# A change to a kernel

A Trainium2 kernel in raw Bass. Each change is traced through the code before it is run; then its result is given, and at the end why.

## The inputs

From the reference program:

~~~python
kernel_name = 'mk_prb_d2_jaxref_r8_7497d0'
~~~

The reference program's inputs, by name, type and shape:

~~~text
L0_attn_x: float32 [1, 2048, 128]
L0_attn_wq: float32 [1024, 128]
L0_attn_w_kv_down: float32 [64, 128]
L0_attn_w_k_up: float32 [1024, 64]
L0_attn_w_v_up: float32 [1024, 64]
L0_attn_wo: float32 [128, 1024]
L0_ffn_weight: float32 [128, 128]
L0_ffn_ln_gamma: float32 [128]
L0_ffn_ln_beta: float32 [128]
L1_attn_q_weight: float32 [128, 16, 8]
L1_attn_v_weight: float32 [128, 16, 8]
L1_attn_out_w: float32 [128, 128]
L1_attn_out_b: float32 [128]
L1_ffn_cn_w1: float32 [128, 128]
L1_ffn_cn_b1: float32 [128]
L1_ffn_cn_w2: float32 [128, 64]
L1_ffn_cn_b2: float32 [64]
L1_ffn_cn_w3: float32 [64, 32]
L1_ffn_cn_b3: float32 [32]
L1_ffn_cn_w4: float32 [32, 1]
L1_ffn_cn_b4: float32 [1]
L1_ffn_gc_w1: float32 [128, 64]
L1_ffn_gc_b1: float32 [64]
L1_ffn_gc_w2: float32 [64, 32]
L1_ffn_gc_b2: float32 [32]
L1_ffn_gc_w3: float32 [32, 1]
L1_ffn_gc_b3: float32 [1]
L1_ffn_adaptive_range: float32 [1]
~~~

## The kernel

This version passes the check below. Parts that the changes do not touch are left out, as marked.

~~~python
from contextlib import ExitStack
import concourse.bass as bass
from concourse import mybir
F32 = mybir.dt.float32
BF16 = mybir.dt.bfloat16
F16 = mybir.dt.float16
I32 = mybir.dt.int32
ALU = mybir.AluOpType
ACT = mybir.ActivationFunctionType
AX = mybir.AxisListType
P = 128
S = 2048
D = 128
H = 16
HD = 64
L = 64
PAIRS = H // 2
CH = 512
NCH = S // CH
NT = S // P
UNITS = sum((4 * c + 4) // 2 for c in range(NCH))
LAG = 2
HIGH_LAG = 4
PBUF = 4
MSHIFT = 2048.0
NEG = -1.0e30
LN_EPS, FFN_EPS, EPS, QB = 1e-5, 1e-3, 1e-5, 128.0
UNIT = [(c, k) for c in range(NCH) for k in range(0, 4 * c + 4, 2)]
CHUNK_END = {u: c for u, (c, k) in enumerate(UNIT) if k == 4 * c + 2}
PIECES = [(t, k, min(CH, (t + 1) * P - k)) for t in range(NT) for k in range(0, (t + 1) * P, CH)]
MAXES = len(PIECES)
PER_SLOT = 2
AHEAD = 12
ROPES = 4 * NCH
ROPE_FIRST = 2
SLOTS = 2 * UNITS
CHUNK_MAXED = {max(p for p, (t, _, _) in enumerate(PIECES) if t // 4 == c): c for c in range(NCH)}
def works_of_slot(w, more):
    def pieces(w):
        e, p = divmod((w + AHEAD) * PER_SLOT, MAXES)
        return [(e, p + j) for j in range(PER_SLOT)] if e < 2 or more else []
    first, second, last = [], [], []
    for e, p in pieces(w - 1):
        if p in CHUNK_MAXED:
            first.append(("mrow", CHUNK_MAXED[p], e))
    for (e, p), place in zip(pieces(w), (first, second)):
        place.append(("max", p, e))
    if more and 0 <= w - ROPE_FIRST < ROPES:
        second.append(("rope", w - ROPE_FIRST, 2))
    for lag, kind in ((1, "sum"), (2, "out")):
        e, u = divmod(w - lag, UNITS)
        if e >= 0 and u in CHUNK_END:
            last.append((kind, CHUNK_END[u], e))
    if w == SLOTS - 1:
        last += [("sum", NCH - 1, 1), ("out", NCH - 1, 1)]
    return first, second, last
def plan(first, more):
    n, slots = first, []
    for w in range(SLOTS):
        places = []
        for place in works_of_slot(w, more):
            places.append([(*use, n + j) for j, use in enumerate(place)])
            n += len(place)
        slots.append(places)
    return slots, n
PROLOGUE = [("rope", r) for r in range(ROPES)]
for _p in range(AHEAD * PER_SLOT):
    PROLOGUE += [("max", _p)] + ([("mrow", CHUNK_MAXED[_p])] if _p in CHUNK_MAXED else [])
PROLOGUE.pop()
BODY, _end = plan(len(PROLOGUE), True)
PER_PAIR = _end - len(PROLOGUE)
assert PER_PAIR % 2 == 0
LAST, _ = plan(len(PROLOGUE), False)
def build(nc, x, wqT, wqpT, wkT, wkpT, wv, woT, mats, cols, rows, cosT, sinT, out):
    with ExitStack() as ctx:
        def sb(name, shape, dt=F32):
            return ctx.enter_context(nc.sbuf_tensor(name, shape, dt))
        def ps(name, shape):
            return ctx.enter_context(nc.psum_tensor(name, shape, F32))
        def sem(name):
            return ctx.enter_context(nc.semaphore(name))
        ST = ps("ST", [P, 2, 2, CH])
        WK = ps("WK", [P, 2, CH])
        OU = ps("OU", [P, CH])
        RS = ps("RS", [P, CH])
        X = sb("X", [P, NT, D])
        XN = sb("XN", [P, NT, D])
        ACC = sb("ACC", [P, NT, D])
        XNT = sb("XNT", [P, S])
        XH = sb("XH", [P, S], F16)
        XL = sb("XL", [P, S], F16)
        LT = sb("LT", [P, S], F16)
        LS = sb("LS", [P, NT, 2, L], F16)
        COS = sb("COS", [P, S])
        SIN = sb("SIN", [P, S])
        WQH = sb("WQH", [P, 2, H * HD], F16)
        WQL = sb("WQL", [P, 2, H * HD], F16)
        WKH = sb("WKH", [P, 2, H * HD], F16)
        WKL = sb("WKL", [P, 2, H * HD], F16)
        GG = sb("GG", [P, H * D])
        MA = sb("MA", [P, mats.shape[1]])
        CO = sb("CO", [P, cols.shape[1]])
        RW = sb("RW", [1, rows.shape[1]])
        QS = sb("QS", [P, 2, S], F16)
        QM = sb("QM", [HD + 1, 2, S], F16)
        KK = sb("KK", [P, 2, S], F16)
        KL = sb("KL", [HD + 1, 2, S], F16)
        SG = sb("SG", [P, 4, S], F16)
        RA = sb("RA", [P, 2, CH])
        RB = sb("RB", [P, 2, CH])
        PR = sb("PR", [P, PBUF, 2, CH])
        PL = sb("PL", [P, PBUF, 2, CH], F16)
        OS = sb("OS", [P, 2, CH])
        RSS = sb("RSS", [P, 2, CH])
        RL = sb("RL", [P, 2, 4])
        MP = sb("MP", [P, NT, 4])
        NM = sb("NM", [P, NT])
        MM = sb("MM", [P, 2, 4], F16)
        MT = sb("MT", [4, 2, P], F16)
        ST6 = sb("ST6", [P, NT, 6])
        MV = sb("MV", [P, NT, 2])
        SD = sb("SD", [P, NT])
        RD = sb("RD", [P, NT])
        AM = sb("AM", [P, 4])
        AMG = sb("AMG", [P, 4])
        EX = sb("EX", [P, 4])
        IV = sb("IV", [P, 4])
        SC = sb("SC", [P, 8])
        TC = sb("TC", [P, 16])
        ONE = sb("ONE", [P, 32], BF16)
        IDB = sb("IDB", [P, P], BF16)
        IDH = sb("IDH", [P, P], F16)
        MK = sb("MK", [P, 2, P], BF16)
        SEL = sb("SEL", [P, 1])
        EPSC = sb("EPSC", [P, 2])
        WT = sb("WT", [P, 2 * D])
        RAW = PR[:, :, :, :].rearrange("p b j n -> p (b j n)")
        WQ = RAW[:, 0:2 * H * HD].rearrange("p (a n) -> p a n", a=2)
        WKU = RAW[:, 2 * H * HD:4 * H * HD].rearrange("p (a n) -> p a n", a=2)
        WV = QS[0:HD, :, :].bitcast(F32).rearrange("p s n -> p (s n)").rearrange("p (h a l) -> p h a l", h=H, a=2)
        WO = KK[0:HD, :, :].bitcast(F32).rearrange("p s n -> p (s n)").rearrange("p (h m) -> p h m", h=H)
        Z = SG[:, 0:2, :].bitcast(F32).rearrange("p a n -> p (a n)").rearrange("p (t d) -> p t d", d=D)
        ZT = XNT
        PH = PR[:, :, :, :].bitcast(BF16).rearrange("p b j (n two) -> p b j n two", two=2)[:, :, :, :, 1]
        def mat(n, rows_=P, cols_=D):
            return MA[0:rows_, n * D:n * D + cols_]
# ... lines 147 to 154 left out
        xn_ready, xnt_ready = sem("xn_ready"), sem("xnt_ready")
        xt_copied = sem("xt_copied")
        split_ready, am_ready, amg_ready = sem("split_ready"), sem("am_ready"), sem("amg_ready")
        wd_ready = sem("wd_ready")
        latt_ready, latt_used = sem("latt_ready"), sem("latt_used")
        lats_ready, lats_used = sem("lats_ready"), sem("lats_used")
        gg_ready, gg_used = sem("gg_ready"), sem("gg_used")
        const_ready = sem("const_ready")
        z_ready, zt_ready, zt_copied = sem("z_ready"), sem("zt_ready"), sem("zt_copied")
        zmax_ready, zmaxg_ready, wf_ready = sem("zmax_ready"), sem("zmaxg_ready"), sem("wf_ready")
        ffn_ready = sem("ffn_ready")
        rope_ready, max_ready, mrow_ready = sem("rope_ready"), sem("max_ready"), sem("mrow_ready")
        sum_ready, out_ready = sem("sum_ready"), sem("out_ready")
        rope_copied, rope_product, rope_summed = sem("rope_copied"), sem("rope_product"), sem("rope_summed")
        high_ready, low_ready = sem("high_ready"), sem("low_ready")
        stacked = [sem("slot0_stacked"), sem("slot1_stacked")]
        piece_done, mneg_ready, mparts_ready = sem("piece_done"), sem("mneg_ready"), sem("mparts_ready")
        mt_copied, mrow_stacked = sem("mt_copied"), [sem("mrow_stacked0"), sem("mrow_stacked1")]
        scores_ready, probs_ready, low_probs = sem("scores_ready"), sem("probs_ready"), sem("low_probs")
        unit_summed, chunk_copied = sem("unit_summed"), sem("chunk_copied")
        rl_ready, acc_ready = sem("rl_ready"), sem("acc_ready")
        x1_stats, x1_std, x1n, x1t, x1t_copied = (sem("x1_stats"), sem("x1_std"), sem("x1n"), sem("x1t"),
                                                  sem("x1t_copied"))
        m1_ready, m1_copied = sem("m1_ready"), sem("m1_copied")
        gc_mm, gc_act, gc_done = sem("gc_mm"), sem("gc_act"), sem("gc_done")
        cn_mm, cn_act, cn_tw, cn_out = sem("cn_mm"), sem("cn_act"), sem("cn_twist"), sem("cn_out")
        y_ready, y_done, stored = sem("y_ready"), sem("y_done"), sem("stored")
        block = ctx.enter_context(nc.Block())
        def bank_of(n):
            return n % 2
        def bank_read(kind, a, e, i):
            if kind == "rope":
                return rope_copied, i * ROPES + a + 1
            if kind == "max":
                return piece_done, i * (2 * MAXES) + e * MAXES + a + 1
            chunks = i * (2 * NCH) + e * NCH + a
            if kind == "mrow":
                return mt_copied, chunks + 1
            return (rl_ready, chunks + 1) if kind == "sum" else (acc_ready, chunks + NCH + 1)
        @block.sync
        def _(sp):
            sp.dma_start(X[:, :, :], x.rearrange("(t p) d -> p t d", p=P)).then_inc(x_in, 16)
            sp.dma_start(MA[:, :], mats).then_inc(m_in, 16)
            sp.dma_start(CO[:, :], cols).then_inc(m_in, 16)
            sp.dma_start(RW[:, :], rows).then_inc(m_in, 16)
            sp.dma_start(WQ[:, 0, :], wqT).then_inc(w_in, 16)
            sp.dma_start(WQ[:, 1, :], wqpT).then_inc(w_in, 16)
            for half in range(2):
                sp.dma_start(WKU[half * L:half * L + L, 0, :], wkT).then_inc(w_in, 16)
                sp.dma_start(WKU[half * L:half * L + L, 1, :], wkpT).then_inc(w_in, 16)
            sp.dma_start(COS[:, :], cosT).then_inc(t_in, 16)
            sp.dma_start(SIN[:, :], sinT).then_inc(t_in, 16)
            for half in range(2):
                sp.dma_start(WV[:, :, half, :], wv.rearrange("(h d) l -> d h l", d=HD)).then_inc(g_in, 16)
            sp.dma_start(WO[:, :, :], woT.rearrange("(h d) m -> d h m", d=HD)).then_inc(g_in, 16)
            def stack(slot):
                q0 = slot * HD
                for dst, part in ((QS[0:HD, slot, :], 0), (QS[HD:P, slot, :], 1), (QM[0:HD, slot, :], 0),
                                  (KK[0:HD, slot, :], 2), (KK[HD:P, slot, :], 2), (KL[0:HD, slot, :], 3)):
                    sp.dma_start(dst, SG[q0:q0 + HD, part, :]).then_inc(stacked[slot], 16)
            def mrow(i, e, c):
                sp.wait_ge(mt_copied, i * (2 * NCH) + e * NCH + c + 1)
                sp.dma_start(QM[HD:HD + 1, e % 2, c * CH:(c + 1) * CH], MT[:, c % 2, :]).then_inc(mrow_stacked[c % 2], 16)
            sp.wait_ge(low_ready, 2 * NCH)
            sp.wait_ge(high_ready, 2 * NCH)
            stack(0)
            stack(1)
            mrow(0, 0, 0)
            mrow(0, 0, 1)
            def pair(i, more):
                for e, c in ((0, 2), (0, 3), (1, 0), (1, 1)):
                    mrow(i, e, c)
                if more:
                    sp.wait_ge(low_ready, i * (2 * NCH) + 4 * NCH)
                    sp.wait_ge(high_ready, i * (2 * NCH) + 4 * NCH)
                    sp.wait_ge(scores_ready, i * SLOTS + UNITS)
                    stack(0)
                for e, c in ((1, 2), (1, 3)) + (((2, 0), (2, 1)) if more else ()):
                    mrow(i, e, c)
                if more:
                    sp.wait_ge(scores_ready, i * SLOTS + SLOTS)
                    stack(1)
            with sp.Fori(0, PAIRS - 1) as i:
                pair(i, True)
            pair(PAIRS - 1, False)
            for c in range(NCH):
                sp.wait_ge(y_done, c + 1)
                sp.dma_start(out.rearrange("(t p) d -> p t d", p=P)[:, 4 * c:4 * c + 4, :],
                             X[:, 4 * c:4 * c + 4, :]).then_inc(stored, 16)
            sp.wait_ge(stored, 16 * NCH)
        @block.tensor
        def _(pe):
            def tile_T(src_tile, c, copied, n):
                bank = ST[:, c // 2, c % 2, :]
                for t in range(4):
                    mm = pe.transpose(bank[:, t * P:(t + 1) * P], src_tile(4 * c + t), mat(IDENT))
                mm.then_inc(n, 1)
            pe.wait_ge(m_in, 48)
            for c in range(NCH):
                pe.wait_ge(xn_ready, 4 * c + 4)
                tile_T(lambda t: XN[:, t, :], c, None, xnt_ready)
            pe.wait_ge(wd_ready, 1)
            for c in range(NCH):
                pe.wait_ge(xt_copied, c + 1)
                pe.wait_ge(split_ready, c + 1)
                pe.matmul(ST[:, c // 2, c % 2, :], WT[:, 0:P], XNT[:, c * CH:(c + 1) * CH],
                          start=True, stop=True).then_inc(latt_ready, 1)
            for g in range(2):
                for t in range(8):
                    mm = pe.matmul(WK[:, g, t * L:(t + 1) * L], XNT[:, (8 * g + t) * P:(8 * g + t + 1) * P],
                                   WT[:, 0:L], start=True, stop=True, skip_group_check=True)
                mm.then_inc(lats_ready, 1)
            pe.wait_ge(g_in, 48)
            for h in range(H):
                bank = (OU, RS)[h // 4 % 2]
                if h % 4 == 0 and h >= 8:
                    pe.wait_ge(gg_used, h // 4 - 1)
                mm = pe.matmul(bank[:, h % 4 * D:(h % 4 + 1) * D],
                               WV[:, h, :, :].rearrange("d a l -> d (a l)"), WO[:, h, :],
                               start=True, stop=True, skip_group_check=True)
                if h % 4 == 3:
                    mm.then_inc(gg_ready, 1)
            for c in range(NCH):
                pe.wait_ge(latt_used, c + 1)
                pe.wait_ge(z_ready, 4 * c + 4)
                tile_T(lambda t: Z[:, t, :], c, None, zt_ready)
            pe.wait_ge(wf_ready, 1)
            for c in range(NCH):
                pe.wait_ge(zt_copied, c + 1)
                for t in range(4):
                    mm = pe.matmul(ST[:, c // 2, c % 2, t * P:(t + 1) * P],
                                   ZT[:, (4 * c + t) * P:(4 * c + t + 1) * P], WT[:, P:2 * P],
                                   start=True, stop=True, skip_group_check=True)
                mm.then_inc(ffn_ready, 1)
            pe.wait_ge(acc_ready, NCH)
            pe.wait_ge(lats_used, 2)
            pe.wait_ge(gg_used, 4)
            pe.wait_ge(const_ready, 1)
            pe.sem_inc(unit_summed, PBUF)
            def rope(r, n, pair_):
                kind, c, swapped = r // (2 * NCH), r // 2 % NCH, r % 2
                bank = WK[:, bank_of(n), :]
                cs = slice(c * CH, (c + 1) * CH)
                def w(t):
                    return t[:, swapped, 0:P] if isinstance(pair_, int) and pair_ == 0 else t[:, swapped, bass.ds(pair_ * P, P)]
                if kind == 0:
                    pe.matmul(bank, w(WQH), XH[:, cs], start=True, stop=False)
                    pe.matmul(bank, w(WQH), XL[:, cs], start=False, stop=False)
                    mm = pe.matmul(bank, w(WQL), XH[:, cs], start=False, stop=True)
                else:
                    pe.matmul(bank, w(WKH), LT[:, cs], start=True, stop=False)
                    mm = pe.matmul(bank, w(WKL), LT[:, cs], start=False, stop=True)
                mm.then_inc(rope_ready, 1)
            def max_piece(p, n, slot):
                t, k, w = PIECES[p]
                bank = WK[:, bank_of(n), 0:w]
                diagonal = k + w == (t + 1) * P
                mm = pe.matmul(bank, QS[:, slot, t * P:(t + 1) * P], KK[:, slot, k:k + w],
                               start=True, stop=not diagonal)
                if diagonal:
                    mm = pe.matmul(WK[:, bank_of(n), w - P:w], IDB[:, :], MK[:, 0, :], start=False, stop=True)
                mm.then_inc(max_ready, 1)
            def mrow(c, n, chunks):
                pe.wait_ge(mparts_ready, chunks + 1)
                pe.transpose(WK[:, bank_of(n), :].bitcast(F16)[0:4, 0:P], MM[:, c % 2, :], IDH[:, :])\
                    .then_inc(mrow_ready, 1)
            def scores(g, j):
                slot, (c, k0) = g // UNITS % 2, UNIT[g % UNITS]
                for k in (k0 + j,):
                    n0 = max(0, k - 4 * c) * P
                    bank = ST[:, g % 2, j, n0:CH]
                    q = slice(c * CH + n0, (c + 1) * CH)
                    diagonal = k >= 4 * c
                    pe.matmul(bank, KK[:, slot, k * P:(k + 1) * P], QS[:, slot, q], start=True, stop=False)
                    mm = pe.matmul(bank, KL[:, slot, k * P:(k + 1) * P], QM[:, slot, q],
                                   start=False, stop=not diagonal)
                    if diagonal:
                        mm = pe.matmul(ST[:, g % 2, j, n0:n0 + P], IDB[:, :], MK[:, 1, :],
                                       start=False, stop=True)
                if j == 1:
                    mm.then_inc(scores_ready, 1)
            def values(g):
                c, k0 = UNIT[g % UNITS]
                b = g % PBUF
                n0 = [max(0, k0 + j - 4 * c) * P for j in range(2)]
                for j in range(2):
                    pe.matmul(OU[:, n0[j]:CH], LS[:, k0 + j, :, :].rearrange("p a l -> p (a l)"),
                              PH[:, b, j, n0[j]:CH], start=(k0 + j == 0), stop=False, skip_group_check=True)
                for j in range(2):
                    pe.matmul(OU[HD * j:HD * j + HD, n0[j]:CH], LS[:, k0 + j, 0, :], PL[:, b, j, n0[j]:CH],
                              start=False, stop=(k0 == 4 * c + 2), skip_group_check=True)
                for j in range(2):
                    row = 0 if c == 0 else 64 * j
                    for part, src in enumerate((PH, PL)):
                        mm = pe.matmul(RS[row + 32 * part:row + 32 * part + 32, n0[j]:CH], ONE[:, :],
                                       src[:, b, j, n0[j]:CH], start=(k0 == 0 and (j == 0 or c > 0)),
                                       stop=(k0 == 4 * c + 2), skip_group_check=True)
                mm.then_inc(unit_summed, 1)
            def sums(e, c, n):
                rows_ = HD if c == 0 else P
                for t in range(4):
                    mm = pe.matmul(WK[:, bank_of(n), t:t + 1], RSS[0:rows_, c % 2, t * P:(t + 1) * P],
                                   SEL[0:rows_, :], start=True, stop=True, skip_group_check=True)
                mm.then_inc(sum_ready, 1)
            def outs(e, c, n, i):
                g = (GG[:, bass.ds(i * (2 * D) + e * D, D)] if not isinstance(i, int)
                     else GG[:, (2 * i + e) * D:(2 * i + e + 1) * D])
                for t in range(4):
                    mm = pe.matmul(WK[:, bank_of(n), t * P:(t + 1) * P], OS[:, c % 2, t * P:(t + 1) * P], g,
                                   start=True, stop=True, skip_group_check=True)
                mm.then_inc(out_ready, 1)
            def pair(i, slots, more):
                units = i * SLOTS
                used = []
                def work(kind, a, e, n):
                    if len(used) < 2:
                        pe.wait_ge(acc_ready, i * (2 * NCH) + NCH)
                        pe.wait_ge(piece_done, i * (2 * MAXES) + AHEAD * PER_SLOT)
                    else:
                        pe.wait_ge(*bank_read(*used[-2], i))
                    used.append((kind, a, e))
                    if kind == "rope":
                        rope(a, n, i + 1)
                    elif kind == "mrow":
                        mrow(a, n, i * (2 * NCH) + e * NCH + a)
                    elif kind == "max":
                        if a == 0:
                            pe.wait_ge(stacked[e % 2], i * 96 + 96 * (e // 2 + 1))
                        max_piece(a, n, e % 2)
                    else:
                        pe.wait_ge(chunk_copied, i * (2 * NCH) + e * NCH + a + 1)
                        if kind == "sum":
                            sums(e, a, n)
                        else:
                            outs(e, a, n, i)
                for w, (first, second, last) in enumerate(slots):
                    e = w // UNITS
                    g = w + LAG
                    made = g < SLOTS or more
                    for use in first:
                        work(*use)
                    if made:
                        c, k0 = UNIT[g % UNITS]
                        if k0 == 0:
                            pe.wait_ge(mrow_stacked[c % 2], i * 64 + 32 * (g // UNITS) + 16 * (c // 2) + 16)
                        pe.wait_ge(probs_ready, units + g - 1)
                        scores(g, 0)
                    for use in second:
                        work(*use)
                    if made:
                        scores(g, 1)
                    c, k0 = UNIT[w % UNITS]
                    if w == 0:
                        pe.wait_ge(acc_ready, i * (2 * NCH) + NCH)
                    elif k0 == 0:
                        pe.wait_ge(chunk_copied, i * (2 * NCH) + e * NCH + c)
                    pe.wait_ge(low_probs, units + w + 1)
                    values(w)
                    for use in last:
                        work(*use)
            for n, (kind, a) in enumerate(PROLOGUE):
                if n >= 2:
                    was, b = PROLOGUE[n - 2]
                    pe.wait_ge({"rope": rope_product, "max": piece_done, "mrow": mt_copied}[was], b + 1)
                if kind == "rope":
                    rope(a, n, 0)
                elif kind == "max":
                    if a == 0:
                        pe.wait_ge(stacked[0], 96)
                    max_piece(a, n, 0)
                else:
                    mrow(a, n, a)
            pe.wait_ge(mrow_stacked[0], 16)
            for g in range(LAG):
                scores(g, 0)
                scores(g, 1)
            with pe.Fori(0, PAIRS - 1) as i:
                pair(i, BODY, True)
            pair(PAIRS - 1, LAST, False)
            pe.wait_ge(chunk_copied, H * NCH)
            pe.matmul(OU[:, 0:D], mat(V1), mat(Q1), start=True, stop=True).then_inc(m1_ready, 1)
            pe.wait_ge(m1_copied, 1)
            pe.matmul(OU[:, 0:D], WT[:, 0:D], mat(WO1T), start=True, stop=True).then_inc(m1_ready, 1)
            pe.wait_ge(m1_copied, 2)
            pe.matmul(OU[:, 0:D], mat(Q1T), WT[:, D:2 * D], start=True, stop=True).then_inc(m1_ready, 1)
            pe.wait_ge(probs_ready, H * UNITS)
            for c in range(NCH):
                pe.wait_ge(x1n, 4 * c + 4)
                tile_T(lambda t: XN[:, t, :], c, None, x1t)
            pe.wait_ge(gc_done, 1)
            pe.matmul(RS[0:64, 0:1], mat(GW1, P, 64), TC[:, 4:5], start=True, stop=True).then_inc(gc_mm, 1)
            pe.wait_ge(gc_act, 1)
            pe.matmul(RS[0:32, 0:1], mat(GW2, 64, 32), TC[0:64, 5:6], start=True, stop=True).then_inc(gc_mm, 1)
            pe.wait_ge(gc_act, 2)
            pe.matmul(RS[:, 0:1], mat(GW3, 32, P), TC[0:32, 6:7], start=True, stop=True).then_inc(gc_mm, 1)
            pe.wait_ge(gc_act, 3)
            for cyc in range(3):
                for c in range(NCH):
                    n = cyc * NCH + c
                    cs = slice(c * CH, (c + 1) * CH)
                    bank, twist = ST[:, c // 2, c % 2, :], WK[:, c % 2, :]
                    if cyc == 0:
                        pe.wait_ge(x1t_copied, 4)
                    else:
                        pe.wait_ge(cn_out, n - NCH + 1)
                    if cyc == 0 and c == 0:
                        pe.wait_ge(acc_ready, H * NCH + 4)
                    if n >= 2:
                        pe.wait_ge(cn_out, n - 1)
                    src = XNT if cyc == 0 else COS
                    pe.matmul(twist, mat(PERM), src[:, cs], start=True, stop=True)
                    pe.matmul(bank, mat(CW1), src[:, cs], start=True, stop=True).then_inc(cn_mm, 1)
                    pe.wait_ge(cn_act, 4 * n + 1)
                    pe.matmul(bank[0:64, :], mat(CW2, P, 64), RA[:, 0, :], start=True, stop=True)\
                        .then_inc(cn_mm, 1)
                    pe.wait_ge(cn_act, 4 * n + 2)
                    pe.matmul(bank[0:32, :], mat(CW3, 64, 32), RA[0:64, 1, :], start=True, stop=True)\
                        .then_inc(cn_mm, 1)
                    pe.wait_ge(cn_act, 4 * n + 3)
                    pe.matmul(bank, mat(CW4, 32, P), RB[0:32, 0, :], start=True, stop=True).then_inc(cn_mm, 1)
            pe.wait_ge(m1_copied, 3)
            for c in range(NCH):
                pe.wait_ge(cn_out, 2 * NCH + NCH)
                bank = ST[:, c // 2, c % 2, :]
                for t in range(4):
                    ts = slice((4 * c + t) * P, (4 * c + t + 1) * P)
                    o = bank[:, t * P:(t + 1) * P]
                    pe.matmul(o, XNT[:, ts], GG[:, 0:D], start=True, stop=False, skip_group_check=True)
                    pe.matmul(o, COS[:, ts], mat(IDENT), start=False, stop=False, skip_group_check=True)
                    mm = pe.matmul(o, RW[:, D:2 * D], RW[:, 0:D], start=False, stop=True, skip_group_check=True)
                mm.then_inc(y_ready, 1)
        @block.vector
        def _(v):
            chain = [0]
            def link(ins):
                chain[0] += 1
                ins.then_inc(dve, 1)
                v.wait_ge(dve, chain[0])
            def stats(src, eps_col, ready, std):
                for t in range(NT):
                    last = v.bn_stats(ST6[:, t, :], src[:, t, :])
                link(last)
                for t in range(NT):
                    last = v.bn_aggr(MV[:, t, :], ST6[:, t, :])
                last.then_inc(ready, 1)
                v.wait_ge(std, 1)
                link(v.reciprocal(RD[:, :], SD[:, :]))
# ... lines 502 to 594 left out
                v.wait_ge(ffn_ready, c + 1)
                v.scalar_tensor_tensor(out=ACC[:, 4 * c:4 * c + 4, :].rearrange("p t d -> p (t d)"),
                                       in0=ST[:, c // 2, c % 2, :], scalar=SC[:, 5:6],
                                       in1=X[:, 4 * c:4 * c + 4, :].rearrange("p t d -> p (t d)"),
                                       op0=ALU.mult, op1=ALU.add).then_inc(acc_ready, 1)
            v.wait_ge(t_in, 32)
            def max_of(p, n, h):
                t, k, w = PIECES[p]
                v.wait_ge(max_ready, h * MAXES + p + 1)
                v.tensor_reduce(MP[:, t, k // CH:k // CH + 1], WK[:, bank_of(n), 0:w], AX.X, ALU.max)\
                    .then_inc(piece_done, 1)
            def mneg(c, i, e):
                chunks = i * (2 * NCH) + e * NCH + c
                v.wait_ge(piece_done, (i * (2 * MAXES) + e * MAXES) + max(p for p, d in CHUNK_MAXED.items() if d == c) + 1)
                best = MP[:, 4 * c:4 * c + 4, 0]
                if c:
                    v.tensor_reduce(NM[:, 4 * c:4 * c + 4], MP[:, 4 * c:4 * c + 4, 0:c + 1], AX.X, ALU.max)\
                        .then_inc(mneg_ready, 1)
                    best = NM[:, 4 * c:4 * c + 4]
                    v.wait_ge(mneg_ready, i * (2 * NCH - 2) + e * (NCH - 1) + c)
                if not (isinstance(i, int) and i == 0 and e == 0 and c < 2):
                    v.wait_ge(mrow_ready, chunks - 1)
                v.tensor_scalar(MM[:, c % 2, :], best, -1.0 / MSHIFT, None, ALU.mult).then_inc(mparts_ready, 1)
            def mrow_copy(c, n, chunks):
                v.wait_ge(mrow_ready, chunks + 1)
                v.tensor_copy(MT[:, c % 2, :], WK[:, bank_of(n), :].bitcast(F16)[0:4, 0:P]).then_inc(mt_copied, 1)
            def low_of(g, units):
                c, k0 = UNIT[g % UNITS]
                b = g % PBUF
                v.wait_ge(probs_ready, units + g + 1)
                if k0 < 4 * c:
                    last = v.tensor_tensor(PL[:, b, :, :], PR[:, b, :, :], PH[:, b, :, :], ALU.subtract)
                else:
                    for j in range(2):
                        n0 = (k0 + j - 4 * c) * P
                        last = v.tensor_tensor(PL[:, b, j, n0:CH], PR[:, b, j, n0:CH], PH[:, b, j, n0:CH],
                                               ALU.subtract)
                last.then_inc(low_probs, 1)
            def recip(c, n, chunks):
                v.wait_ge(sum_ready, chunks + 1)
                v.reciprocal(RL[:, c % 2, :], WK[:, bank_of(n), 0:4]).then_inc(rl_ready, 1)
            def add_out(c, n, chunks):
                v.wait_ge(out_ready, chunks + 1)
                v.wait_ge(rl_ready, chunks + 1)
                v.wait_ge(acc_ready, chunks + NCH)
                for t in range(4):
                    a = ACC[:, 4 * c + t, :]
                    last = v.scalar_tensor_tensor(out=a, in0=WK[:, bank_of(n), t * P:(t + 1) * P],
                                                  scalar=RL[:, c % 2, t:t + 1], in1=a,
                                                  op0=ALU.mult, op1=ALU.add)
                last.then_inc(acc_ready, 1)
            def works(uses, i):
                for kind, a, e, n in uses:
                    h = i * 2 + e
                    chunks = i * (2 * NCH) + e * NCH + a
                    if kind == "max":
                        t, k, _ = PIECES[a]
                        if k == 0 and t % 4 == 0:
                            v.wait_ge(mparts_ready, i * (2 * NCH) + e * NCH + t // 4)
                        max_of(a, n, h)
                        if a in CHUNK_MAXED:
                            mneg(CHUNK_MAXED[a], i, e)
                    elif kind == "mrow":
                        v.wait_ge(mrow_stacked[a % 2], i * 64 + 32 * e + 16 * (a // 2))
                        mrow_copy(a, n, chunks)
                    elif kind == "sum":
                        recip(a, n, chunks)
                    elif kind == "out":
                        add_out(a, n, chunks)
            def pair(i, slots):
                for w, (first, second, last) in enumerate(slots):
                    low_of(w, i * SLOTS)
                    works(first, i)
                    works(second, i)
                    works(last, i)
            for n, (kind, a) in enumerate(PROLOGUE):
                if kind == "rope":
                    r, c, swapped = a, a // 2 % NCH, a % 2
                    v.wait_ge(rope_ready, r + 1)
                    if r >= 2 and swapped == 0:
                        v.wait_ge(low_ready, r // 2)
                    v.tensor_tensor(RB[:, swapped, :], WK[:, bank_of(n), :],
                                    (COS, SIN)[swapped][:, c * CH:(c + 1) * CH], ALU.mult)\
                        .then_inc(rope_product, 1)
                elif kind == "max":
                    max_of(a, n, 0)
                    if a in CHUNK_MAXED:
                        mneg(CHUNK_MAXED[a], 0, 0)
                else:
                    mrow_copy(a, n, a)
            with v.Fori(0, PAIRS - 1) as i:
                pair(i, BODY)
            pair(PAIRS - 1, LAST)
            v.wait_ge(acc_ready, H * NCH + 4)
            for t in range(NT):
                last = v.bn_stats(ST6[:, t, :], ACC[:, t, :])
            link(last)
            for t in range(NT):
                last = v.bn_aggr(MV[:, t, :], ST6[:, t, :])
            last.then_inc(x1_stats, 1)
            v.wait_ge(x1_std, 1)
            link(v.reciprocal(RD[:, :], SD[:, :]))
            for t in range(NT):
                v.tensor_scalar(XN[:, t, :], ACC[:, t, :], MV[:, t, 0:1], RD[:, t:t + 1],
                                ALU.subtract, ALU.mult).then_inc(x1n, 1)
            v.wait_ge(m1_ready, 1)
            v.tensor_tensor(WT[:, 0:D], OU[:, 0:D], mat(BLK), ALU.mult).then_inc(m1_copied, 1)
            v.wait_ge(m1_ready, 2)
            v.tensor_copy(WT[:, D:2 * D], OU[:, 0:D]).then_inc(m1_copied, 1)
            v.wait_ge(m1_ready, 3)
            v.tensor_copy(GG[:, 0:D], OU[:, 0:D]).then_inc(m1_copied, 1)
            link(v.tensor_scalar(TC[:, 10:11], CO[:, C_B4:C_B4 + 1], 0.5, None, ALU.mult))
            link(v.tensor_scalar(TC[:, 11:12], CO[:, G_B3:G_B3 + 1], 0.5, None, ALU.mult))
            v.wait_ge(x1t_copied, 4)
            link(v.tensor_reduce(TC[:, 7:8], XNT[:, :], AX.X, ALU.add))
            v.tensor_scalar(TC[:, 4:5], TC[:, 7:8], 1.0 / S, None, ALU.mult).then_inc(gc_done, 1)
            v.wait_ge(gc_act, 3)
            link(v.tensor_scalar(TC[:, 8:9], TC[:, 7:8], 0.7, None, ALU.mult))
            link(v.tensor_scalar(TC[:, 0:1], TC[:, 8:9], CO[:, AR:AR + 1], 0.1, ALU.mult, ALU.add))
            link(v.tensor_scalar(TC[:, 1:2], CO[:, AR:AR + 1], 0.3, None, ALU.mult))
            for n in range(3 * NCH):
                c = n % NCH
                cs = slice(c * CH, (c + 1) * CH)
                src = XNT if n < NCH else COS
                v.wait_ge(cn_act, 4 * n + 4)
                link(v.tensor_scalar(RB[:, 1, :], RB[:, 1, :], TC[:, 1:2], TC[:, 0:1], ALU.mult, ALU.add))
                link(v.tensor_tensor(RB[:, 1, :], RB[:, 1, :], WK[:, c % 2, :], ALU.mult))
                v.tensor_tensor(COS[:, cs], src[:, cs], RB[:, 1, :], ALU.add).then_inc(cn_out, 1)
            for c in range(NCH):
                v.wait_ge(y_ready, c + 1)
                v.tensor_tensor(X[:, 4 * c:4 * c + 4, :].rearrange("p t d -> p (t d)"),
                                ACC[:, 4 * c:4 * c + 4, :].rearrange("p t d -> p (t d)"),
                                ST[:, c // 2, c % 2, :], ALU.add).then_inc(y_done, 1)
        @block.scalar
        def _(act):
            act.wait_ge(var_ready, 1)
            act.activation(SD[:, :], MV[:, :, 1], ACT.Sqrt, bias=EPSC[:, 0:1]).then_inc(std_ready, 1)
            for c in range(NCH):
                act.wait_ge(xnt_ready, c + 1)
                act.activation(XNT[:, c * CH:(c + 1) * CH], ST[:, c // 2, c % 2, :], ACT.Copy)\
                    .then_inc(xt_copied, 1)
            act.wait_ge(var_ready, 2)
            act.activation(SD[:, :], MV[:, :, 1], ACT.Sqrt, bias=EPSC[:, 1:2]).then_inc(std_ready, 1)
            for c in range(NCH):
                act.wait_ge(zt_ready, c + 1)
                act.wait_ge(lats_ready, 2)
                act.wait_ge(split_ready, NCH)
                act.activation(ZT[:, c * CH:(c + 1) * CH], ST[:, c // 2, c % 2, :], ACT.Copy)\
                    .then_inc(zt_copied, 1)
            def high(k, n):
                kind, c = divmod(k, NCH)
                act.wait_ge(rope_summed, n + 1)
                act.activation(SG[:, 2 * kind, c * CH:(c + 1) * CH], RB[:, 0, :], ACT.Copy).then_inc(high_ready, 1)
            def probs(g, units):
                c, k0 = UNIT[g % UNITS]
                act.wait_ge(scores_ready, units + g + 1)
                act.wait_ge(unit_summed, units + g + 1)
                if k0 < 4 * c:
                    last = act.activation(PR[:, g % PBUF, :, :], ST[:, g % 2, :, :], ACT.Exp, scale=SC[:, 0:1])
                else:
                    for j in range(2):
                        n0 = (k0 + j - 4 * c) * P
                        last = act.activation(PR[:, g % PBUF, j, n0:CH], ST[:, g % 2, j, n0:CH], ACT.Exp,
                                              scale=SC[:, 0:1])
                last.then_inc(probs_ready, 1)
            def copy_chunk(e, c, w, i):
                act.wait_ge(unit_summed, i * SLOTS + PBUF + w + 1)
                if e == 0 and c < 2:
                    act.wait_ge(acc_ready, i * (2 * NCH) + NCH)
                else:
                    act.wait_ge(out_ready, i * (2 * NCH) + e * NCH + c - 1)
                rows_ = HD if c == 0 else P
                act.activation(RSS[0:rows_, c % 2, :], RS[0:rows_, :], ACT.Copy)
                act.activation(OS[:, c % 2, :], OU[:, :], ACT.Copy).then_inc(chunk_copied, 1)
            def rope_copy(r, n, i):
                act.wait_ge(rope_ready, i * ROPES + ROPES + r + 1)
                act.wait_ge(rope_product, i * ROPES + ROPES + r - 1)
                act.activation(RA[:, r % 2, :], WK[:, bank_of(n), :], ACT.Copy).then_inc(rope_copied, 1)
            def pair(i, slots, more):
                for w, (first, second, last) in enumerate(slots):
                    k, odd = divmod(w - ROPE_FIRST - HIGH_LAG, 2)
                    if more and not odd and 0 <= k < 2 * NCH:
                        if k == 0:
                            act.wait_ge(stacked[0], i * 96 + 96)
                            act.wait_ge(stacked[1], i * 96 + 96)
                        high(k, i * (2 * NCH) + 2 * NCH + k)
                    for kind, a, e, n in second:
                        if kind == "rope":
                            rope_copy(a, n, i)
                    if w + LAG < SLOTS or more:
                        probs(w + LAG, i * SLOTS)
                    e, u = divmod(w, UNITS)
                    if u in CHUNK_END:
                        copy_chunk(e, CHUNK_END[u], w, i)
            for k in range(2 * NCH):
                high(k, k)
            for g in range(LAG):
                probs(g, 0)
            with act.Fori(0, PAIRS - 1) as i:
                pair(i, BODY, True)
            pair(PAIRS - 1, LAST, False)
            act.wait_ge(x1_stats, 1)
            act.activation(SD[:, :], MV[:, :, 1], ACT.Sqrt, bias=EPSC[:, 0:1]).then_inc(x1_std, 1)
# ... lines 798 to 823 left out
        def _(pool):
# ... lines 825 to 830 left out
            def rotated(k):
                kind, c = divmod(k, NCH)
                return 2 * kind, slice(c * CH, (c + 1) * CH)
            def add(k, n):
                pool.wait_ge(rope_product, n * 2 + 2)
                pool.tensor_tensor(RB[:, 0, :], RB[:, 0, :], RB[:, 1, :], ALU.add).then_inc(rope_summed, 1)
            def low(k, n):
                part, cs = rotated(k)
                pool.wait_ge(high_ready, n + 1)
                pool.tensor_tensor(SG[:, part + 1, cs], RB[:, 0, :], SG[:, part, cs], ALU.subtract)\
                    .then_inc(low_ready, 1)
            for k in range(2 * NCH):
                add(k, k)
                low(k, k)
            with pool.Fori(0, PAIRS - 1) as i:
                for k in range(2 * NCH):
                    part, cs = rotated(k)
# ... lines 848 to 855 left out
def causal(transposed):
    import numpy as np
    m = np.triu(np.full((P, P), NEG, np.float32), 1)
    return m.T if transposed else m
def rotary():
    import numpy as np
    inv = (1.0 / np.float32(10000.0) ** (np.arange(0, HD, 2, dtype=np.float32) / np.float32(HD))).astype(np.float32)
    ang = (np.arange(S, dtype=np.float32)[None, :] * inv[:, None]).astype(np.float64)
    cos, sin = np.cos(ang).astype(np.float32), np.sin(ang).astype(np.float32)
    return np.concatenate([cos] * 4), np.concatenate([-sin, sin] * 2)
def twist():
    import numpy as np
    m = np.zeros((D, D), np.float32)
    for target, (source, sign) in enumerate(((2, 1), (3, -1), (0, -1), (1, 1))):
        for j in range(32):
            m[source * 32 + j, target * 32 + j] = sign
    return m
def kernel(**inputs):
# ... lines 874 to 878 left out
    def swapped(w):
        return w.reshape(H, 2, HD // 2, -1)[:, ::-1].reshape(H * HD, -1)
    def wide(a):
        a = a if a.ndim == 2 else a[None, :]
        full = np.zeros((P, D), np.float32)
        full[:a.shape[0], :a.shape[1]] = a
        return full
    def every(v, n=P):
        return np.broadcast_to(v.reshape(1, -1), (n, v.size))
# ... lines 888 to 891 left out
    mats = [np.eye(P, dtype=np.float32), np.concatenate([wd, wd], 1), g["L0_ffn_weight"],
            every(g["L0_ffn_ln_gamma"]), every(g["L0_ffn_ln_beta"]), causal(False), causal(True),
            q1, q1.T, v1, g["L1_attn_out_w"].T, blocks, twist(),
            g[c + "w1"], g[c + "w2"], g[c + "w3"], np.broadcast_to(g[c + "w4"], (32, P)),
# ... lines 896 to 904 left out
    arrays = dict(
# ... lines 906 to 908 left out
        cosT=cos, sinT=sin)
    nc = bacc.Bacc("TRN2", target_bir_lowering=False, num_devices=1)
    arrays = {k: np.ascontiguousarray(a) for k, a in arrays.items()}
    args = {k: nc.dram_tensor(k, a.shape, mb.dt.from_np(a.dtype), kind="ExternalInput").ap()
            for k, a in arrays.items()}
    args["out"] = nc.dram_tensor("out", (S, D), F32, kind="ExternalOutput").ap()
# ... lines 915 to 918 left out
~~~

## The check

Each version is built for the chip and then run in the instruction-level simulator with its race detector on. The run must end, and the outputs must be finite and agree with the reference within bounds. A version can fail by a data race, a semaphore race, a deadlock, NaN or inf, wrong values, a read of memory that it has not written, or a refusal by the build. The simulator fills memory that was never written with NaN and refuses most reads of bytes that still belong to an earlier tile.

## Change 1, to the kernel above

~~~diff
--- before.py
+++ after.py
@@ -19,7 +19,7 @@
 NCH = S // CH
 NT = S // P
 UNITS = sum((4 * c + 4) // 2 for c in range(NCH))
-LAG = 2
+LAG = 3
 HIGH_LAG = 4
 PBUF = 4
 MSHIFT = 2048.0
@@ -30,7 +30,7 @@
 PIECES = [(t, k, min(CH, (t + 1) * P - k)) for t in range(NT) for k in range(0, (t + 1) * P, CH)]
 MAXES = len(PIECES)
 PER_SLOT = 2
-AHEAD = 12
+AHEAD = 13
 ROPES = 4 * NCH
 ROPE_FIRST = 2
 SLOTS = 2 * UNITS
@@ -66,7 +66,6 @@
 PROLOGUE = [("rope", r) for r in range(ROPES)]
 for _p in range(AHEAD * PER_SLOT):
     PROLOGUE += [("max", _p)] + ([("mrow", CHUNK_MAXED[_p])] if _p in CHUNK_MAXED else [])
-PROLOGUE.pop()
 BODY, _end = plan(len(PROLOGUE), True)
 PER_PAIR = _end - len(PROLOGUE)
 assert PER_PAIR % 2 == 0
@@ -221,8 +220,9 @@
             stack(1)
             mrow(0, 0, 0)
             mrow(0, 0, 1)
+            mrow(0, 0, 2)
             def pair(i, more):
-                for e, c in ((0, 2), (0, 3), (1, 0), (1, 1)):
+                for e, c in ((0, 3), (1, 0), (1, 1)):
                     mrow(i, e, c)
                 if more:
                     sp.wait_ge(low_ready, i * (2 * NCH) + 4 * NCH)
@@ -234,6 +234,7 @@
                 if more:
                     sp.wait_ge(scores_ready, i * SLOTS + SLOTS)
                     stack(1)
+                    mrow(i, 2, 2)
             with sp.Fori(0, PAIRS - 1) as i:
                 pair(i, True)
             pair(PAIRS - 1, False)
@@ -424,8 +425,12 @@
                     max_piece(a, n, 0)
                 else:
                     mrow(a, n, a)
-            pe.wait_ge(mrow_stacked[0], 16)
             for g in range(LAG):
+                c, k0 = UNIT[g]
+                if k0 == 0:
+                    pe.wait_ge(mrow_stacked[c % 2], 16)
+                if g >= 2:
+                    pe.wait_ge(probs_ready, g - 1)
                 scores(g, 0)
                 scores(g, 1)
             with pe.Fori(0, PAIRS - 1) as i:
@@ -661,11 +666,12 @@
                         recip(a, n, chunks)
                     elif kind == "out":
                         add_out(a, n, chunks)
-            def pair(i, slots):
+            def pair(i, slots, more):
                 for w, (first, second, last) in enumerate(slots):
-                    low_of(w, i * SLOTS)
                     works(first, i)
                     works(second, i)
+                    if w + 1 < SLOTS or more:
+                        low_of(w + 1, i * SLOTS)
                     works(last, i)
             for n, (kind, a) in enumerate(PROLOGUE):
                 if kind == "rope":
@@ -681,10 +687,13 @@
                     if a in CHUNK_MAXED:
                         mneg(CHUNK_MAXED[a], 0, 0)
                 else:
+                    if a == 2:
+                        v.wait_ge(mrow_stacked[0], 16)
                     mrow_copy(a, n, a)
+            low_of(0, 0)
             with v.Fori(0, PAIRS - 1) as i:
-                pair(i, BODY)
-            pair(PAIRS - 1, LAST)
+                pair(i, BODY, True)
+            pair(PAIRS - 1, LAST, False)
             v.wait_ge(acc_ready, H * NCH + 4)
             for t in range(NT):
                 last = v.bn_stats(ST6[:, t, :], ACC[:, t, :])
~~~

### Trace

1. The hunks in order.
 - `LAG` 2→3: the distance of `scores`/`probs` ahead of `values`; touches ST, PR, `probs_ready`, `scores_ready`.
 - `AHEAD` 12→13: two more max pieces in the prologue; WK banks, `piece_done`.
 - `PROLOGUE.pop()` removed: the list now depends on what lies at its end.
 - SP prologue gains `mrow(0, 0, 2)`; `pair` drops (0, 2) and ends with `mrow(i, 2, 2)`: QM row 64, MT, `mrow_stacked[0]`.
 - PE prologue scores gain waits on `mrow_stacked` and `probs_ready`.
 - `low_of` moves one slot earlier on the vector engine: PL, `low_probs`.
 - Vector prologue waits on `mrow_stacked[0]` before copying mrow 2; `low_of(0, 0)` precedes the loop; `more` is passed.

2. Constants. UNITS = 2+4+6+8 = 20, SLOTS = 40, MAXES = 4+8+12+16 = 40. CHUNK_MAXED is {3:0, 11:1, 23:2, 39:3}; CHUNK_END is units 1, 5, 11, 19. The prologue holds 16 ropes, max 0..25 and mrow 0, 1, 2, so 45 entries; mrow 2 is n=42, max 24 n=43, max 25 n=44. With `AHEAD` 12 the popped entry was mrow 2, which slot 0 supplied through `pieces(-1)` = 22, 23. Now `pieces(-1)` is 24, 25 and supplies none, so no mrow is lost or doubled.

3. The body's mrows. `(w-1+13)*2` gives e=0 c=3 at w=7; e=1 c=0..3 at w=9, 13, 19, 27; e=2 c=0, 1, 2 at w=29, 33, 39. That is 8. PER_PAIR = 80+8+16+8+8 = 120, even, so the assertion holds. Bank parity from 45 to 165 repeats.

4. Does the start of a pair reuse a WK bank too early? The first works are n=45 and 46 (max 26, 27). For i=0 the earlier users are n=43 and 44, max 24 and 25; `pe.wait_ge(piece_done, ... + AHEAD * PER_SLOT)` is 26 and covers both. For i>0 the earlier users are the sum and the out of slot 39; `acc_ready >= i*8+4` comes after both reads, since `add_out` waits on `rl_ready`. In the prologue n=44 waits `mt_copied >= 3` and n=43 waits `piece_done >= 24`. No bank is overwritten early.

5. MM and MT in the prologue. `mneg(2)` writes MM[:,0] after `mrow_ready >= 1`, so the transpose of mrow 0 is done; `mneg_ready` then stands at 2, as `0+0+c` asks. `mrow_copy(2)` writes MT[:,0] after `v.wait_ge(mrow_stacked[0], 16)`, the same count that the body formula gives for e=0, a=2. Can a 16 be met by a mix of two DMAs? SP issues mrow 2 only at `mt_copied >= 3`, after that wait; thus the first 16 belong to mrow 0 alone, which meets the Trainium skill's DMA warning that only the full count shows landed data. Closed.

6. SP order in a pair: (0,3), (1,0), (1,1), then `stack(0)` after `scores_ready >= i*40+20`, then (1,2), (1,3), (2,0), (2,1), then `stack(1)` after 40, then (2,2). The copies come at w=7, 9, 13, 19, 27, 29, 33, 39, in the same order. `mt_copied` for (2,2) is i*8+11; the prologue's 3 plus 8 per pair gives exactly that. Does PE stall on SP meanwhile? Scores of unit 39 are made at w=36, so `stack(1)` can go. Unit 42 at w=39 needs `mrow_stacked[1]` of (2,1), issued before `stack(1)`. The row of (2,2) is first needed by g=6 of the next pair at w=3, with threshold (i+1)*64+32. Its QM destination in slot 0 was last read before `scores_ready` i*40+20. The last pair skips it, and its own (0,2) came from i=6. No cycle here.

7. The tight spot at w=23: `scores(26)` needs row (1,2), which sits behind `stack(0)` and `high_ready`/`low_ready` i*8+16. The last `high` is at scalar slot 20, before `probs(23)`. Its ropes 14 and 15 are issued by PE at w=16 and 17. PE is not blocked before 23, so the count arrives. The Pool's loop body is partly left out, but the change does not alter its numbering.

8. ST and PR with three units ahead. `scores(g)` writes ST[:, g%2] after `probs_ready >= units+g-1`, so `probs(g-2)` is done. In the prologue g=2 waits `probs_ready >= 1`, and UNIT[2]=(1,0) waits `mrow_stacked[1] >= 16`. `probs(g)` writes PR[g%4] after `unit_summed >= units+g+1`; with the initial 4 this means `values(g-4)`. PE at slot w needs `probs(w+1)`, which needs `values(w-3)`: no deadlock with four buffers.

9. `probs(2)` now writes PR buffer 2 before the loop, which is the WKU area. Scores follow stacked KK, which follows ropes that consumed WKH and WKL, the split of WKU. The conversion lines are left out, but `probs` waits on `scores_ready`, which stands after that chain.

10. `low_of(w+1)` runs in vector slot w before `last`. It waits `probs_ready >= units+w+2`; `probs(w+1)` is issued at scalar slot w-2, from scores at PE slot w-2. `values(w)` gets `low_probs >= units+w+1` from slot w-1, or from `low_of(0, 0)`. The PL buffer is free because `probs(g)` already waited for `values(g-4)`. At w=39 `low_of(40)` serves the next pair's unit 0 (40%4 = 0, same buffer); the last pair stops at 39. Each unit is counted once.

11. Does moving `last` behind `low_of` make a cycle at w=39? PE does values(39), then sum, waiting on `copy_chunk` at scalar slot 39, which follows `probs(42)`; that needs `scores(42)` (earlier in PE slot 39) and values(38). The vector's `low_of(40)` needs `probs(40)`, made at scalar slot 37. Sum and out then proceed. At chunk ends such as w=1, `probs(4)` needs `unit_summed >= 5`, `values(0)`, ahead of the copy. It ends without a wait on the future.

12. Stacked operands and MP. Max p=0 of e=1 comes at w=7 and of e=2 at w=27, both before the scores at w=17 and 37, with `stacked` counts i*96+96 and +192. Max 39 of e=0 is at w=6, of e=1 at w=26, before the scores whose counts release the stacks; the Trainium skill states that matmuls complete in program order. Max 24 of e=2 at w=39 waits `mparts_ready` i*8+11, given by `mneg(2)` at w=38. MP is safe.

13. Weighing. No fault was found. The riskiest new access is the early MT[:,0] write by `mrow_copy(2)` with its DMA into QM, closed by `v.wait_ge(mrow_stacked[0], 16)`; next is the third unit of scores into ST[:,0], closed by `pe.wait_ge(probs_ready, g - 1)`. All semaphore totals agree across loop trips. The version should pass.

Verdict before the run: it passes the check (chance of passing: 91 in 100).

### Result

The version passed the check.

## Why change 1 passed

A near version failed with a data race:

~~~text
RaceCondition: Single-core race (core 0)
READ(QM) without proper synchronization with prior op WRITE(QM) that updates mrow_stacked1 to 16, but this READ only waited on mrow_stacked1 >= 0. The prior op is SDMA packets on HWDGE queue of SP (qSPDynamicHW) engines 0,1,2,3 (#28 on engine 0).
Prior Instruction I-84 :  SP DMACopy wait:S[mt_copied]>=2 out=[dt.float16@QM_set+262656:[[4096, 1], [128, 4], [1, 128]]] in=[dt.float16@MT_set+128:[[256, 4], [1, 1], [1, 128]]] queue=qSPDynamicHW mode=Copy oob_is_err=True cce_op=AluOpType.bypass single_packet=False ant_dge_precooked=False  update:S[mrow_stacked1]+=16
[cut]
~~~

From that version to this one:

~~~diff
--- before.py
+++ after.py
@@ -426,6 +426,10 @@
                 else:
                     mrow(a, n, a)
-            pe.wait_ge(mrow_stacked[0], 16)
             for g in range(LAG):
+                c, k0 = UNIT[g]
+                if k0 == 0:
+                    pe.wait_ge(mrow_stacked[c % 2], 16)
+                if g >= 2:
+                    pe.wait_ge(probs_ready, g - 1)
                 scores(g, 0)
                 scores(g, 1)
~~~

The easiest place to break is the third prologue unit. With `LAG = 3` the loop `for g in range(LAG)` reaches g=2, and UNIT[2] is (1, 0). This is the first unit of chunk 1, so `scores` reads `QM[:, slot, q]` from column 512 on, row 64 included. That row is the one `mrow(0, 0, 1)` sends from MT by DMA, counted on `mrow_stacked[1]`. The old line `pe.wait_ge(mrow_stacked[0], 16)` covers chunk 0 only, which was enough while g stopped at 1.

The near version kept that old line, and its message shows the result. The write is the DMA with `wait:S[mt_copied]>=2`, out at `QM_set+262656` = 64·4096 + 512, updating `mrow_stacked1`. The READ waited only for `mrow_stacked1 >= 0`. The message cuts the reader's id; it is likely PE's second matmul of `scores` at g=2.

Here `if k0 == 0: pe.wait_ge(mrow_stacked[c % 2], 16)` gives g=2 that wait. Full 16 is needed: the Trainium skill says only the full count shows that a DMA's data landed.

The companion `pe.wait_ge(probs_ready, g - 1)` keeps g=2 from overwriting ST[:, 0] before `probs(0)` has read it. No run shows that line's absence alone (not run).

The trace in hindsight. The forecast was right. Step 8 decided it: "UNIT[2]=(1,0) waits `mrow_stacked[1] >= 16`" is the exact wait the near version lacked. Step 13 ranked the MT[:,0] copy first, then the ST[:,0] scores. The near run broke at the QM row instead, whose closing line step 8 had already quoted.

The recounts agree: 45 prologue entries, mrow 2 at n=42, 120 works per pair, mrows at w=7, 9, 13, 19, 27, 29, 33, 39, and `mt_copied` i*8+11 for (2,2).



Step 7 rests partly on the left-out Pool loop, and step 9 on left-out weight-split lines. The pass settles both in the simulator; it settles nothing about the chip.

To carry over. When a software pipeline's lead grows, list the extra units its prologue now issues and check that each gets the waits the steady loop gives it: a unit that opens a new chunk may read data counted on another semaphore.
